# A change to a kernel

A Trainium2 kernel in raw Bass. Each change is traced through the code before it is run; then its result is given, and at the end why.

## The inputs

The reference program's inputs, by name, type and shape:

~~~text
x: float32 [8192, 128]
adj: int32 [8192, 8192]
L1_gnn_W: float32 [128, 128]
L1_gnn_a: float32 [256, 1]
L2_gnn_W: float32 [128, 128]
L2_gnn_a: float32 [256, 1]
L3_gnn_W: float32 [128, 128]
L3_gnn_a: float32 [256]
~~~

## The kernel

This version passes the check below. Parts that the changes do not touch are left out, as marked.

~~~python
from contextlib import ExitStack
import concourse.bass as bass
from concourse import mybir
F32 = mybir.dt.float32
BF16 = mybir.dt.bfloat16
FP8 = mybir.dt.float8e4
I32 = mybir.dt.int32
U32 = mybir.dt.uint32
U8 = mybir.dt.uint8
U16 = mybir.dt.uint16
ALU = mybir.AluOpType
ACT = mybir.ActivationFunctionType
AXX = mybir.AxisListType.X
P = 128
N = 8192
F = 128
T = N // P
WORD = 16
WPG = P // WORD
# ... lines 20 to 25 stand in the diff
SIZES = (12, 3, 2, 2, 5)
GROUPS = len(SIZES)
FIRST = [sum(SIZES[:g]) for g in range(GROUPS)]
SURE = 2
HALF = SLOTS // 2
LATER = 2
SRT = (SLOTS + 7) // 8 * 8
CI = 512
NC = N // CI
# ... lines 35 to 39 left out
PW = N // PIECES
# ... lines 41 to 63 left out
def hold(eng, sem, value):
    eng.wait_ge(sem, value)
    if not isinstance(value, int):
        eng.sem_inc(SPARE[0], 1)
# ... lines 68 to 82 left out
class Steps:
    def __init__(self, eng, sem, base=0):
        self.eng, self.sem, self.base, self.n = eng, sem, base, 0
    def did(self, ins):
        self.n += 1
        ins.then_inc(self.sem, 1)
    def settle(self):
        if self.base + self.n > 0:
            self.eng.wait_ge(self.sem, self.base + self.n)
    def do(self, ins):
        self.did(ins)
        self.settle()
class Tally:
    def __init__(self, eng, sem, start=0):
        self.eng, self.sem, self.n = eng, sem, 0
# ... lines 98 to 102 left out
    def did(self, ins):
        self.n += 1
        ins.then_inc(self.sem, 1)
    def settle(self):
        n, self.n = self.n, 0
        self.wait(n)
    def do(self, ins):
# ... lines 110 to 116 stand in the diff
        adjb = sb("adjb", [P, PIECES, PW], I32)
        stage = sb("stage", [P, 2, T, CI], FP8)
        lone = sb("lone", [P, 2, 2, CI], FP8)
        top = sb("top", [P, 2, CI], F32)
        merged = sb("merged", [P, CI], F32)
# ... lines 122 to 127 stand in the diff
        many_high = sb("many_high", [P, DEEP - 1, MORE], F32)
        srt = sb("srt", [P, SRT], F32)
        bit = sb("bit", [P, SRT], I32)
        base = sb("base", [P, SRT], I32)
        pad = sb("pad", [P, SRT], F32)
        junk = sb("junk", [P, T], F32)
        idx = sb("idx", [P, 2, SRT], U32)
        need = sb("need", [P, 2, 4], BF16)
        need_i = sb("need_i", [1, 2, 4], I32)
        missed = sb("missed", [P, 1], F32)
        missed_all = sb("missed_all", [P, 1], F32)
        flag = sb("flag", [P, 1], I32)
        ones = sb("ones", [P, 1], BF16)
        tp = [ctx.enter_context(nc.psum_tensor(f"tp{i}", [P, TRB, P], BF16)) for i in range(2)]
        tally = ctx.enter_context(nc.psum_tensor("tally", [P, T, COLS], F32))
        first_ps = ctx.enter_context(nc.psum_tensor("first_ps", [P, 2, CI], F32))
        sums = ctx.enter_context(nc.psum_tensor("sums", [P, 2, CI], F32))
        cnt, code_ps, before = tally[:, :, COLS - 1], tally[:, :, 0:WPG], tally[:, :, WPG:COLS - 1]
        turned_ps = tp[1][:, :, :].rearrange("p a b -> p (a b)").bitcast(F32)
        need_ps = tp[1][0:1, 0, 0:8].bitcast(F32)
        high = keys[:, 0:NW]
        low_half = adjb[:, :, :].bitcast(BF16).rearrange("p h (n two) -> p h n two", two=2)[:, :, :, 0]
        x_in = sem("x_in")
        x_copied = sem("x_copied")
        split = sem("split")
        low_ready = sem("low_ready")
        low_in = sem("low_in")
        adj_in = [sem(f"adj_in{h}") for h in range(PIECES)]
        transposed = sem("transposed")
# ... lines 157 to 162 stand in the diff
        need_made = sem("need_made")
        need_summed = sem("need_summed")
        need_in = sem("need_in")
        sums_ready = sem("sums_ready")
        sums_used = sem("sums_used")
        top_turned = sem("top_turned")
        top_merged = sem("top_merged")
# ... lines 170 to 173 left out
        idx_ready = sem("idx_ready")
# ... lines 175 to 188 left out
        block = ctx.enter_context(nc.Block())
        lim = xs[:, :, :, :].rearrange("p k t f -> p (k t f)").bitcast(F32)[:, 0:N]
        FJ = 32
        xb = stage[:, 0, :, :].rearrange("p a b -> p (a b)").bitcast(F32)[:, 0:FJ * F]
        fb_rows = stage[:, 1, :, :].rearrange("p a b -> p (a b)").bitcast(I32)
        tmp = adjb[:, :, :].rearrange("p h n -> p (h n)").bitcast(F32)[:, 0:FJ * F]
        @block.sync
        def _(sp):
            sp.dma_start(nm[:, :, :], x.rearrange("(t p) f -> p t f", p=P)).then_inc(x_in, 16)
            for h in range(PIECES):
                sp.dma_start(adjb[:, h, :], adj[0:P, h * PW:(h + 1) * PW]).then_inc(adj_in[h], 16)
            with sp.Fori(1, T) as t:
                for h in range(PIECES):
                    hold(sp, transposed, (t - 1) * 8 + (h + 1) * HT)
                    sp.dma_start(adjb[:, h, :], adj[bass.ds(t * P, P), h * PW:(h + 1) * PW]).then_inc(adj_in[h], 16)
            sp.wait_ge(flag_ready, 1)
            more = sp.value_load(flag[0:1, 0:1], min_val=0, max_val=1)
            with sp.If(more != 0):
                with sp.Fori(0, T) as t:
                    hold(sp, fb_adj_used, t + 1)
                    sp.dma_start(fb_rows, adj[bass.ds(t * P, P), :]).then_inc(fb_adj, 16)
                    with sp.Fori(0, N // FJ) as s:
                        hold(sp, fb_step, (t * (N // FJ) + s) * 3 + 1)
                        sp.dma_start(
                            xb, x[bass.ds(s * FJ, FJ), :].rearrange("j f -> (j f)").partition_broadcast(P),
# ... lines 214 to 222 stand in the diff
            extra = Tally(pool, low_in, 16)
            pool.sem_inc(blanked, 1)
            for free in (upper_free, lower_free, rest_free):
                pool.sem_inc(free, 1)
            def gather(k, first, number, done):
                for s in range(first, first + number):
                    pool.indirect_dma_start(ring[:, s, :], None, x_ext,
                                            bass.IndirectOffsetOnAxis(ap=idx[:, k, s:s + 1], axis=0)).then_inc(done, 16)
# ... lines 231 to 234 left out
            def tile(t, k, paced=True):
# ... lines 236 to 238 left out
                hold(pool, idx_ready, t + 1)
# ... lines 240 to 249 left out
                gather(k, FIRST[1], SIZES[1], low_in)
                pool.reg_add(extra.reg, extra.reg, 16 * SIZES[1])
                hold(pool, need_in, t + 1)
                for g in range(SURE, GROUPS):
                    rows = pool.value_load(need_i[0:1, k, g - SURE:g - SURE + 1], min_val=0, max_val=P)
                    with pool.If(rows != 0):
                        gather(k, FIRST[g], SIZES[g], low_in)
                        pool.reg_add(extra.reg, extra.reg, 16 * SIZES[g])
                    with pool.If(rows == 0):
                        nc.gpsimd.memset(ring[:, FIRST[g]:FIRST[g] + SIZES[g], :], -BIG).then_inc(blanked, 1)
# ... lines 260 to 262 left out
                tile(it * 2 + 1, 1)
            tile(T - 2, 0, False)
            tile(T - 1, 1, False)
            report()
            pool.wait_ge(missed_ready, 1)
            nc.gpsimd.partition_all_reduce(missed_all[:, :], missed[:, :], P, bass.bass_isa.ReduceOp.max).then_inc(missed_shared, 1)
# ... lines 269 to 278 stand in the diff
                            if quad > 0:
                                act.wait_ge(stage_out[q], quad * STORES * 16)
                        hold(act, transposed, t * 8 + e + 1)
                        nc.scalar.activation(stage[:, q, e * TRB:(e + 1) * TRB, k * P:(k + 1) * P],
                                             tp[e % 2][:, :, :].bitcast(U16), ACT.Sign, saturate=False).then_inc(evacuated, 1)
                    if e == 0 and needs:
# ... lines 285 to 290 left out
            def store(quad, piece):
# ... lines 292 to 294 left out
                rows = mask_t[quad, :, piece * g * CI:(piece + 1) * g * CI]
# ... lines 296 to 309 left out
        def _(pe):
            pe.wait_ge(split, 5)
            def turn(t, e):
# ... lines 313 to 315 left out
                for i in range(TRB):
                    j = (e * TRB + i) * P
                    last = nc.tensor.transpose(tp[e % 2][:, i, :], low_half[:, j // PW, j % PW:j % PW + P], ident_b[:, :])
                last.then_inc(transposed, 1)
            def rows_in_need(s, k, turns):
                hold(pe, evacuated, (s + 2) * 8 + 2 if turns else T * 8 + 2)
                hold(pe, need_made, s + 1)
                nc.tensor.matmul(need_ps, ones[:, :], need[:, k % 2, :], start=True, stop=True).then_inc(need_summed, 1)
            def count(q, k, e):
                for g in range(e * TRB, (e + 1) * TRB):
                    last = nc.tensor.matmul(tally[:, g, :], stage[:, q, g, k * P:(k + 1) * P], powers[:, :], start=True, stop=True)
                return last
            def firsts_of(p, q, n):
                hold(pe, lone_made, p)
                for a in range(2):
                    last = nc.tensor.matmul(first_ps[:, a, :], firsts[:, :], stage[:, q, 2 * n + a, :], start=True, stop=True)
# ... lines 332 to 339 left out
            def turn_top(quad):
                hold(pe, top_merged, quad + 1)
                for k in range(TC):
                    last = nc.tensor.transpose(turned_ps[:, k * P:(k + 1) * P], merged[:, k * P:(k + 1) * P], ident[:, :])
                last.then_inc(top_turned, 1)
            def phase(t, q, k, turns=True, needs=True, quad=None, tops=True):
                for e in range(8):
# ... lines 347 to 370 left out
                    elif k == TC - 1 and e == 7:
                        hold(pe, evacuated, t * 8 + 8 + 2)
                        for a in range(2):
                            last = nc.tensor.matmul(first_ps[:, a, :], firsts[:, :], stage[:, q, a, :], start=True, stop=True)
                        last.then_inc(first_made, 1)
                    if turns and e >= 2:
# ... lines 377 to 381 left out
                        if e == 7:
                            last.then_inc(counted, 1)
# ... lines 384 to 394 left out
        @block.vector
        def _(dve):
            dve.sem_inc(sums_used, 1)
            dve.sem_inc(cnt_used, 1)
            steps = Steps(dve, dve_step)
            side = Steps(dve, side_step)
# ... lines 401 to 406 stand in the diff
                nc.vector.tensor_copy(xs[:, k, :, :], nm[:, :, :]).then_inc(split, 1)
                dve.wait_ge(split, 2 * k + 1)
                if k < 2:
                    nc.vector.tensor_tensor(out=nm[:, :, :], in0=nm[:, :, :], in1=xs[:, k, :, :], op=ALU.subtract).then_inc(split, 1)
                    dve.wait_ge(split, 2 * k + 2)
            dve.wait_ge(low_in, 16)
            def pair(p, n):
                hold(dve, sums_ready, p + 1)
                if n == 0:
                    nc.vector.tensor_copy(top[:, :, :], sums[:, :, :]).then_inc(sums_used, 1)
                else:
                    nc.vector.tensor_tensor(out=top[:, :, :], in0=top[:, :, :], in1=sums[:, :, :], op=ALU.max).then_inc(sums_used, 1)
            def larger(to, first, second, number):
                tree.settle()
                return nc.vector.tensor_tensor(out=ring[:, to:to + number, :], in0=ring[:, first:first + number, :],
                                               in1=ring[:, second:second + number, :], op=ALU.max)
            def into(s, first, second):
                tree.settle()
                one = lambda i: nm[:, bass.ds(s, 1), :] if i is None else ring[:, i:i + 1, :]
                return nc.vector.tensor_tensor(out=nm[:, bass.ds(s, 1), :], in0=one(first), in1=one(second), op=ALU.max)
            def merge(quad):
                hold(dve, sums_used, (quad + 1) * (T // 2) + 1)
                nc.vector.tensor_tensor(out=merged[:, :], in0=top[:, 0, :], in1=top[:, 1, :], op=ALU.max).then_inc(top_merged, 1)
            def take_top(quad):
                hold(dve, top_turned, quad + 1)
                tiles = nm[:, bass.ds(quad * TC, TC), :].rearrange("p k f -> p (k f)")
                nc.vector.tensor_tensor(out=tiles, in0=tiles, in1=turned_ps, op=ALU.max).then_inc(top_used, 1)
            def phase(t, k, extracts=True, finishes=True, quad=None, tops=True):
# ... lines 435 to 438 left out
                def bits(ap):
                    return ap.bitcast(I32)
# ... lines 441 to 443 left out
                x, y = codes[:, :], many[:, :]
                by_group = lambda ap: ap.rearrange("p (g w) -> p g w", w=WPG)
                if tops:
                    merge(quad - 1)
                if finishes:
                    hold(dve, gathered, (old + 1) * 16 * SIZES[0])
# ... lines 450 to 456 stand in the diff
                    hold(dve, top_merged, quad)
                step(0)
                if tops:
                    take_top(quad - 1)
# ... lines 461 to 470 stand in the diff
                    side.settle()
                    side.did(nc.vector.tensor_reduce(due[:, bass.ds(s, 1)], junk[:, :], axis=AXX, op=ALU.add))
                step(1)
                if extracts:
                    steps.settle()
                    side.settle()
                    nc.vector.tensor_tensor(out=by_group(x), in0=code_ps, in1=by_group(high), op=ALU.subtract).then_inc(cnt_used, 1)
                if finishes:
                    into(old, 0, 2).then_inc(lower_free, 1)
                if extracts:
                    hold(dve, cnt_used, s + 2)
                    steps.do(nc.vector.tensor_scalar(bits(high), bits(x), EXPONENT, None, ALU.bitwise_and))
                    steps.did(nc.vector.tensor_tensor(out=x, in0=x, in1=high, op=ALU.subtract))
                step(2)
                if extracts:
                    steps.settle()
                    steps.did(nc.vector.tensor_tensor(out=bits(x), in0=bits(x), in1=code_no[:, :], op=ALU.bitwise_or))
                    side.did(nc.vector.tensor_tensor(out=bits(high), in0=bits(high), in1=code_no[:, :], op=ALU.bitwise_or))
                    steps.settle()
                    steps.did(nc.vector.max(out=y, in_=x))
                step(3)
                if extracts:
                    steps.settle()
                    steps.did(nc.vector.tensor_scalar(many_no[:, :], bits(y), NW - 1, None, ALU.bitwise_and))
# ... lines 495 to 497 left out
                if extracts:
                    steps.settle()
                    steps.did(nc.vector.tensor_tensor(out=bits(y), in0=bits(y), in1=many_no[:, :], op=ALU.bitwise_xor))
                if finishes:
                    tree.did(larger(h, h, h + h // 4, h // 4))
                for d in range(DEEP - 1):
                    if extracts:
                        steps.settle()
                        steps.did(nc.vector.tensor_scalar(bits(many_high[:, d, :]), bits(y), EXPONENT, None, ALU.bitwise_and))
# ... lines 507 to 512 left out
                    if extracts:
                        steps.settle()
                        if d + 1 < DEEP - 1:
                            steps.did(nc.vector.tensor_tensor(out=y, in0=y, in1=many_high[:, d, :], op=ALU.subtract))
                        side.did(nc.vector.tensor_tensor(out=bits(keys[:, NW + d * MORE:NW + (d + 1) * MORE]), in0=bits(many_high[:, d, :]), in1=many_no[:, :], op=ALU.bitwise_or))
                if finishes:
                    tree.settle()
                    hold(dve, lower_free, old + 2)
                    into(old, None, h).then_inc(rest_free, 1)
                if extracts:
                    side.settle()
                    steps.settle()
                    steps.did(nc.vector.max(out=srt[:, 0:8], in_=keys[:, :]))
                step(5)
                for r in range(1, SRT // 8):
                    if extracts:
                        steps.settle()
                        steps.did(nc.vector.match_replace(out=keys[:, :], in_to_replace=srt[:, 8 * r - 8:8 * r], in_values=keys[:, :], imm_value=0.0))
                        steps.settle()
                        steps.did(nc.vector.max(out=srt[:, 8 * r:8 * r + 8], in_=keys[:, :]))
# ... lines 533 to 549 stand in the diff
                phase(TC + k, k, quad=0, tops=False)
            for quad in range(2, NC):
                for k in range(TC):
                    phase(quad * TC + k, k, quad=quad - 1)
            for k in range(TC):
                phase(T + k, k, extracts=k < 1, finishes=k < 3, quad=NC - 1)
            dve.wait_ge(lower_free, T + 1)
            dve.wait_ge(rest_free, T + 1)
            merge(NC - 1)
            take_top(NC - 1)
# ... lines 560 to 566 stand in the diff
            nc.vector.tensor_reduce(missed[:, :], due[:, :], axis=AXX, op=ALU.max).then_inc(missed_ready, 1)
            dve.wait_ge(missed_shared, 1)
            nc.vector.tensor_copy(flag[:, :], missed_all[:, :]).then_inc(flag_ready, 1)
            dve.wait_ge(flag_ready, 1)
            for q in range(2):
                dve.wait_ge(stage_out[q], NC // 2 * STORES * 16)
            more = dve.value_load(flag[0:1, 0:1], min_val=0, max_val=1)
            with dve.If(more != 0):
                dve.sem_inc(fb_adj_used, 1)
                dve.sem_inc(fb_step, 1)
                chunks = N // FJ
                with dve.Fori(0, T) as t:
                    hold(dve, fb_adj, (t + 1) * 16)
                    nc.vector.tensor_scalar(lim, fb_rows, 0.0, 2.0, ALU.not_equal, ALU.mult).then_inc(nm_done, 1)
                    hold(dve, nm_done, t * 3 + 1)
                    nc.vector.tensor_scalar(lim, lim, -1.0, BIG, ALU.add, ALU.mult).then_inc(nm_done, 1)
                    nc.vector.memset(ring[:, 0, :], -BIG).then_inc(nm_done, 1)
                    hold(dve, nm_done, t * 3 + 3)
                    with dve.Fori(0, chunks) as s:
                        n = (t * chunks + s) * 3 + 1
                        hold(dve, fb_x, (t * chunks + s + 1) * 16)
                        nc.vector.tensor_tensor(
                            out=tmp.rearrange("p (j f) -> p j f", f=F), in0=xb.rearrange("p (j f) -> p j f", f=F),
                            in1=lim[:, bass.ds(s * FJ, FJ)].unsqueeze(2).to_broadcast([P, FJ, F]), op=ALU.min).then_inc(fb_step, 1)
                        hold(dve, fb_step, n + 1)
                        nc.vector.tensor_reduce(ring[:, 1, :], tmp.rearrange("p (j f) -> p f j", f=F), axis=AXX, op=ALU.max).then_inc(fb_step, 1)
# ... lines 593 to 595 left out
                    nc.vector.tensor_copy(nm[:, bass.ds(t, 1), :].rearrange("p o f -> p (o f)"), ring[:, 0, :]).then_inc(fb_adj_used, 1)
                    hold(dve, fb_adj_used, t + 2)
def first_norm(nc, x, X, deg, has, stats):
    with ExitStack() as ctx:
        sem = SEMS[0]
        bn = ctx.enter_context(nc.sbuf_tensor("bn0", [P, T, 6], F32))
        xin = ctx.enter_context(nc.sbuf_tensor("xin", [P, T, F], F32))
        x_in, step, bn_done, ag_done = sem("x_again"), sem("step0"), sem("bn_done"), sem("ag_done")
        block = ctx.enter_context(nc.Block())
# ... lines 605 to 608 left out
        def _(dve):
            s = Steps(dve, step)
            s.do(nc.vector.tensor_scalar(has[:, :], deg[:, :], 1.0, None, ALU.min))
            s.do(nc.vector.tensor_tensor(out=X[:, :, :], in0=X[:, :, :], in1=has[:, :].unsqueeze(2).to_broadcast([P, T, F]), op=ALU.mult))
            dve.wait_ge(x_in, 16)
            s.do(nc.vector.tensor_tensor(out=X[:, :, :], in0=X[:, :, :], in1=xin[:, :, :], op=ALU.add))
            for t in range(T):
                nc.vector.bn_stats(bn[:, t, :], X[:, t, :]).then_inc(bn_done, 1)
            dve.wait_ge(bn_done, T)
            for t in range(T):
                nc.vector.bn_aggr(stats[:, t, :], bn[:, t, :]).then_inc(ag_done, 1)
            dve.wait_ge(ag_done, T)
def attention_layer(nc, layer, W, a_src, a_dst, mask_t, X, has, stats, rstd, ident, lastrow, nhd, dest, out=None):
    cut, fresh = layer == 1, layer <= 2
    with ExitStack() as ctx:
        sb = lambda n, s, d: ctx.enter_context(nc.sbuf_tensor(f"{n}_{layer}", s, d))
        names = [0]
        def sem(n):
            names[0] += 1
            return SEMS[0](f"{n}_{layer}")
        XT = sb("XT", [P, N], F32)
# ... lines 630 to 659 left out
        banks = [ctx.enter_context(nc.psum_tensor(f"bank{i}_{layer}", [P, 512], F32)) for i in range(8)]
        m = sb("m", [P, 2, T, CI], FP8)
        mask_in = [[sem(f"mask_in{b}{k}") for k in range(4)] for b in range(2)]
        def load_mask(sp, c, b, k):
            src = mask_t[bass.ds(c, 1), :, :].rearrange("c p (t n) -> p (c t) n", n=CI)
            sp.dma_start(m[:, b, k * QJ:(k + 1) * QJ, :].bitcast(U8), src[:, k * QJ:(k + 1) * QJ, :]).then_inc(mask_in[b][k], 16)
        with ExitStack() as pctx:
            psem = lambda n: SEMS[0](f"{n}_{layer}")
            if cut:
                B = pctx.enter_context(nc.sbuf_tensor("B_1", [P, T], F32))
                low = pctx.enter_context(nc.sbuf_tensor("low_1", [P, 1], F32))
                rest = pctx.enter_context(nc.sbuf_tensor("rest_1", [P, T], F32))
# ... lines 672 to 677 left out
            block = pctx.enter_context(nc.Block())
# ... lines 679 to 688 left out
            def _(pool):
                pool.wait_ge(dm_sb, 1)
                nc.gpsimd.partition_all_reduce(D[:, 0:1 + cut], dm[:, 0:1 + cut], P, bass.bass_isa.ReduceOp.max).then_inc(d_all, 1)
            @block.tensor
            def _(pe):
                def weights():
                    pe.wait_ge(w_in, 48)
                    nc.tensor.transpose(banks[4][:, 0:P], Wn[:, :], ident[:, :]).then_inc(wt_ps, 1)
# ... lines 697 to 707 left out
                for g in range(NG):
# ... lines 709 to 712 left out
                    for k in range(4):
                        last = nc.tensor.transpose(banks[g % 4][:, k * P:(k + 1) * P], X[:, 4 * g + k, :], ident[:, :])
# ... lines 715 to 726 left out
            def _(act):
                nc.scalar.preload_act_table_set(LN_EXP)
                if fresh:
                    act.wait_ge(eps_made, 1)
                    nc.scalar.activation(rstd[:, :], stats[:, :, 1], ACT.Ln, bias=epsc[:, 0:1]).then_inc(rstd_made, 1)
                    act.wait_ge(rstd_made, 1)
                    nc.scalar.activation(rstd[:, :], rstd[:, :], ACT.Exp, scale=-0.5).then_inc(rstd_made, 1)
# ... lines 734 to 737 left out
                nc.scalar.activation(E[:, :], sdh[:, :, 1], ACT.Exp, bias=nb[:, 0:1], scale=0.8).then_inc(egb, 1)
                nc.scalar.activation(G[:, :], sdh[:, :, 1], ACT.Exp, bias=nb[:, 1:2], scale=0.2).then_inc(egb, 1)
                if cut:
                    nc.scalar.activation(B[:, :], sdh[:, :, 1], ACT.Exp, bias=nb[:, 2:3]).then_inc(egb, 1)
                    nc.scalar.activation(qcol[:, :], zcol[:, :], ACT.Exp, scale=-0.8).then_inc(egb, 1)
            @block.vector
            def _(dve):
                s = Steps(dve, step)
                if not cut:
                    s.do(nc.vector.tensor_tensor(out=cm[:, :], in0=ident[:, :], in1=lastrow[:, :], op=ALU.subtract))
# ... lines 748 to 750 left out
                if fresh:
                    dve.wait_ge(rstd_made, 2)
                    for g in range(T // NORM):
                        at = slice(g * NORM, (g + 1) * NORM)
                        wide = lambda ap: ap.unsqueeze(2).to_broadcast([P, NORM, F])
                        s.do(nc.vector.tensor_tensor(out=X[:, at, :], in0=X[:, at, :], in1=wide(stats[:, at, 0]), op=ALU.subtract))
                        nc.vector.tensor_tensor(out=X[:, at, :], in0=X[:, at, :], in1=wide(rstd[:, at]), op=ALU.mult).then_inc(x_ready, 1)
# ... lines 758 to 767 left out
                if not cut:
                    dve.wait_ge(ev, NG)
                    s.do(nc.vector.tensor_reduce(zc[:, :], XT[:, :], axis=AXX, op=ALU.add))
                    s.do(nc.vector.tensor_scalar(zc[:, :], zc[:, :], 1.0 / N, None, ALU.mult))
# ... lines 772 to 774 left out
                if cut:
                    s.did(nc.vector.tensor_reduce(dm[:, 1:2], sdh[:, :, 0:2], axis=mybir.AxisListType.XY, op=ALU.max))
                    s.do(nc.vector.tensor_reduce(low[:, :], sdh[:, :, 0:2], axis=mybir.AxisListType.XY, op=ALU.min))
                    s.do(nc.vector.tensor_scalar(low[:, :], low[:, :], -1.0, None, ALU.mult))
                    s.do(nc.vector.tensor_tensor(out=dm[:, 1:2], in0=dm[:, 1:2], in1=low[:, :], op=ALU.max))
                nc.vector.tensor_reduce(dm[:, 0:1], sdh[:, :, 1], axis=AXX, op=ALU.max).then_inc(dm_sb, 1)
                dve.wait_ge(d_all, 1)
                for k, r in enumerate((-0.8, -0.2, -1.0)):
                    s.did(nc.vector.tensor_scalar(nb[:, k:k + 1], D[:, 0:1], r, None, ALU.mult))
                if cut:
                    s.did(nc.vector.tensor_scalar(zcol[:, :], sdh[:, :, 0], D[:, 0:1], 0.0, ALU.add, ALU.max))
                s.settle()
                dve.sem_inc(nb_sb, 1)
                dve.wait_ge(egb, 4 if cut else 2)
                if cut:
                    s.do(nc.vector.tensor_scalar(steep[:, :], D[:, 1:2], 2.5 / STEEP, TINY, ALU.mult, ALU.add))
                    s.do(nc.vector.reciprocal(steep[:, :], steep[:, :]))
                    s.do(nc.vector.tensor_scalar(offset[:, :], sdh[:, :, 1], steep[:, 0:1], -STEEP, ALU.mult, ALU.add))
                    s.did(nc.vector.tensor_scalar(lift[:, :], ident[:, :], STEEP, None, ALU.mult))
# ... lines 794 to 888 left out
        def _(sp):
            def store(c):
                hold(sp, x_normed, (c + 1) * TC)
                col = bass.ds(c * TC, TC)
                sp.dma_start(out.rearrange("(t p) f -> p t f", p=P)[:, col, :], X[:, col, :]).then_inc(out_written, 16)
# ... lines 894 to 904 left out
        if cut:
            @block.gpsimd
            def _(pool):
                chain_steps = Tally(pool, chain)
                def next_parts(c):
                    nc.gpsimd.tensor_copy(now[:, :, :], colparts[:, bass.ds(c * TC, TC), :]).then_inc(now_made, 1)
                def next_rowq(c):
                    nc.gpsimd.tensor_copy(rowq[:, :, :], qz[:, bass.ds(c * TC, TC), :]).then_inc(rowq_made, 1)
                next_rowq(0)
                next_parts(0)
                def chunk(c, b):
# ... lines 916 to 925 left out
                    nc.gpsimd.tensor_copy(xt[:, :], XT[:, bass.ds(c * CI, CI)]).then_inc(xt_made, 1)
# ... lines 927 to 929 left out
        else:
            @block.gpsimd
            def _(pool):
                def load(c, b):
                    pool.dma_start(nhc[0:1, b, :], nhd[:, bass.ds(c * CI, CI)]).then_inc(nh_in[b], 16)
# ... lines 935 to 941 left out
        def _(pe):
            def row_terms(c):
                if cut and (not isinstance(c, int) or c > 0):
                    hold(pe, th_done, c)
                nc.tensor.matmul(row_bank[:, :], Urep[:, :], XT[:, bass.ds(c * CI, CI)], start=True, stop=True).then_inc(z_ps, 1)
# ... lines 947 to 1049 left out
        def _(act):
# ... lines 1051 to 1057 left out
            def spread(c):
                hold(act, mv_made, (c + 1) * TC)
                nc.scalar.activation(rs[:, :], mv[:, :, 1], ACT.Ln, bias=epsc[:, 0:1]).then_inc(rs_made, 1)
                hold(act, rs_made, c * 2 + 1)
                nc.scalar.activation(rs[:, :], rs[:, :], ACT.Exp, scale=-0.5).then_inc(rs_made, 1)
            def chunk(c, b, first):
                hold(act, q_used, c + 1)
                hold(act, z_ps, c + 1)
                nc.scalar.activation(z[:, b, :], banks[7][:, :], ACT.Relu, bias=D[:, 0:1]).then_inc(z_made, 1)
                hold(act, z_made, c + 1)
                nc.scalar.activation(qb[:, b, :], z[:, b, :], ACT.Exp, scale=-0.8).then_inc(q_ready, 1)
# ... lines 1069 to 1072 left out
            def row_values(c, b):
# ... lines 1074 to 1077 left out
                nc.scalar.activation(qb[:, b, :], row_bank[:, :], ACT.Relu, bias=D[:, 0:1]).then_inc(z_made, 1)
                hold(act, z_made, c + 1)
                nc.scalar.activation(qb[:, b, :], qb[:, b, :], ACT.Exp, scale=-0.8).then_inc(q_ready, 1)
# ... lines 1081 to 1083 left out
            def limits(c, b, expo_of=None):
                nc.scalar.preload_act_table_set(STEPS_SET)
                for j in range(T):
# ... lines 1087 to 1092 left out
                    nc.scalar.activation(above[:, j % AR, :], lift_ps[j % 2][:, :], ACT.Sigmoid, bias=offset[:, j:j + 1], saturate=False).then_inc(g_made, 1)
# ... lines 1094 to 1101 left out
                nc.scalar.activation(bsum[:, :], den3[:, :, 0], ACT.Copy, scale=THR, bias=TINY).then_inc(bsum_made, 1)
                hold(act, bsum_made, c + 1)
                for k in range(TC):
                    nc.scalar.activation(logs[:, k:k + 1], den3[:, k, 1:2], ACT.Ln, bias=bsum[:, k:k + 1], scale=rowq[:, k, 0:1]).then_inc(ln_done, 1)
                hold(act, ln_done, (c + 1) * TC)
                for k in range(TC):
                    nc.scalar.activation(over[:, k:k + 1], logs[:, k:k + 1], ACT.Relu, bias=rowq[:, k, 1:2], scale=-4.0).then_inc(over_made, 1)
                nc.scalar.activation(part8[:, :], logs[:, :], ACT.Copy, scale=0.8).then_inc(over_made, 1)
                hold(act, over_made, (c + 1) * (TC + 1))
                for k in range(TC):
                    nc.scalar.activation(limit[:, k:k + 1], over[:, k:k + 1], ACT.Exp, bias=part8[:, k:k + 1], scale=-0.8).then_inc(limit_made, 1)
# ... lines 1113 to 1145 left out
        def _(dve):
# ... lines 1147 to 1158 left out
            def ratio_step(c, b, k):
# ... lines 1160 to 1164 left out
                else:
                    nc.vector.tensor_tensor(out=ratio[:, b, :], in0=den3[:, :, 2], in1=safe[:, :], op=ALU.mult).then_inc(ratio_made, 1)
            def post(c, b):
# ... lines 1168 to 1172 left out
                if cut:
                    hold(dve, ratio_made, c + 2)
                    hold(dve, xw_made, c + 1)
                    for k in range(TC):
                        s.did(nc.vector.scalar_tensor_tensor(out=hp[:, k, :], in0=hb[0][:, k * F:(k + 1) * F], scalar=ratio[:, b, k:k + 1],
                                                             in1=hp[:, k, :], op0=ALU.mult, op1=ALU.add))
                    s.settle()
                else:
                    for k in range(2):
                        s.did(nc.vector.reciprocal(rd[:, 2 * k:2 * k + 2], hb[k][:, :].rearrange("p (a n) -> p a n", a=2)[:, :, F]))
                    s.settle()
                    for k in range(2):
                        s.did(nc.vector.tensor_tensor(out=hp[:, 2 * k:2 * k + 2, :], in0=hb[k][:, :].rearrange("p (a n) -> p a n", a=2)[:, :, 0:F],
                                                      in1=rd[:, 2 * k:2 * k + 2].unsqueeze(2).to_broadcast([P, 2, F]), op=ALU.mult))
                    s.settle()
                dve.sem_inc(post_used, 1)
                nc.vector.tensor_scalar(ex, hp[:, :, :], 0.0, None, ALU.min).then_inc(mn_done, 1)
            def post_rest(c, b):
# ... lines 1191 to 1194 left out
                s.do(nc.vector.scalar_tensor_tensor(out=hp[:, :, :], in0=hp[:, :, :], scalar=0.0, in1=ex, op0=ALU.max, op1=ALU.add))
                xc = X[:, bass.ds(c * TC, TC), :]
                s.do(nc.vector.scalar_tensor_tensor(out=xc, in0=hp[:, :, :], scalar=-1.0, in1=xc, op0=ALU.add, op1=ALU.add))
                if cut:
                    dve.sem_inc(num_used, 1)
                for k in range(TC):
                    last = nc.vector.bn_stats(bn[:, k, :], X[:, bass.ds(c * TC + k, 1), :].rearrange("p o f -> p (o f)"))
# ... lines 1202 to 1204 left out
                if cut:
                    hold(dve, mv_made, (c + 1) * TC)
                    s.do(nc.vector.tensor_copy(stats[:, bass.ds(c * TC, TC), :], mv[:, :, :]))
            def standardise(c):
                hold(dve, rs_made, c * 2 + 2)
                hold(dve, mv_made, (c + 1) * TC)
                for k in range(TC):
                    xk = X[:, bass.ds(c * TC + k, 1), :].rearrange("p o f -> p (o f)")
                    nc.vector.tensor_scalar(xk, xk, mv[:, k, 0:1], rs[:, k:k + 1], ALU.subtract, ALU.mult).then_inc(x_normed, 1)
            def weigh(i):
                at = slice(i * GXP, (i + 1) * GXP)
                wide = F if cut else F - 1
                nc.vector.tensor_tensor(out=GX[:, at, 0:wide], in0=X[:, at, 0:wide], in1=G[:, at].unsqueeze(2).to_broadcast([P, GXP, wide]), op=ALU.mult).then_inc(gx_made, 1)
                if not cut:
                    nc.vector.tensor_copy(GX[:, at, F - 1], G[:, at]).then_inc(gx_made, 1)
            def chunk(c, b, first, last_chunk=False):
# ... lines 1221 to 1225 left out
                if cut:
                    hold(dve, th_done, c + 1)
                    def keep(j):
                        if j % QJ == 0:
                            hold(dve, mask_in[b][j // QJ], wait_of(c, b))
                        nc.vector.scalar_tensor_tensor(out=u[:, j % 4, :], in0=theta[:, b, :], scalar=E[:, j:j + 1], in1=m[:, b, j, :],
                                                       op0=ALU.is_le, op1=ALU.mult, saturate=False).then_inc(u_made, 1)
                    keep(0)
                    for j in range(T):
# ... lines 1235 to 1240 left out
                        nc.vector.scalar_tensor_tensor(out=w[:, j % WR, :], in0=q, scalar=E[:, j:j + 1], in1=u[:, j % 4, :],
                                                       op0=ALU.max, op1=ALU.mult).then_inc(w_made, 1)
# ... lines 1243 to 1246 left out
                else:
                    for j in range(T):
# ... lines 1249 to 1253 left out
                        nc.vector.scalar_tensor_tensor(out=w[:, j % WR, :], in0=q, scalar=E[:, j:j + 1], in1=m[:, b, j, :],
                                                       op0=ALU.max, op1=ALU.mult).then_inc(w_made, 1)
# ... lines 1256 to 1271 left out
def program(nc, x, adj, W1, a1, W2, a2, W3, a3, out):
    mask_t = nc.dram_tensor("mask_t", [NC, P, T * CI], U8, kind="Internal").ap()
    x_ext = nc.dram_tensor("x_ext", [N + P, F], F32, kind="Internal").ap()
    nhd = nc.dram_tensor("nhd", [1, N], F32, kind="Internal").ap()
    with ExitStack() as ctx:
        SPARE[:] = [ctx.enter_context(nc.semaphore("spare"))]
        sb = lambda n, s, d: ctx.enter_context(nc.sbuf_tensor(n, s, d))
        X = sb("X", [P, T, F], F32)
        ident = sb("ident", [P, P], F32)
        lastrow = sb("lastrow", [P, P], F32)
        deg = sb("deg", [P, T], F32)
        has = sb("has", [P, T], F32)
        stats = sb("stats", [P, T, 2], F32)
        rstd = sb("rstd", [P, T], F32)
        sel = sb("sel", [P, 3, 1], F32)
        with Phase(nc), ExitStack() as c0:
            sb0 = lambda n, s, d: c0.enter_context(nc.sbuf_tensor(n, s, d))
            ident_b = sb0("ident_b", [P, P], BF16)
# ... lines 1290 to 1301 stand in the diff
                def _(pool):
                    s = Steps(pool, made)
                    s.do(nc.gpsimd.memset(ident[:, :], 0.0))
# ... lines 1305 to 1311 stand in the diff
                    s.do(nc.gpsimd.affine_select(out=power_f, in_=power_f, compare_op=ALU.is_ge, fill=0.0, base=WORD - 1, pattern=[[WORD, WPG]], channel_multiplier=-1))
                    s.do(nc.gpsimd.iota(code_no[:, :], pattern=[[1, NW]], base=0, channel_multiplier=0))
                    s.do(nc.gpsimd.memset(earlier[:, :], 1.0))
                    s.do(nc.gpsimd.affine_select(out=earlier[:, :], in_=earlier[:, :], compare_op=ALU.is_ge, fill=0.0, base=WORD - 1, pattern=[[WORD, WPG - 1]], channel_multiplier=-1))
                    s.do(nc.gpsimd.memset(firsts_f[:, :, :], -1.0))
                    for op, fill, base, pattern, sign in (
                            (ALU.is_ge, 0.0, -1, [[-WORD, WPG], [-1, WORD]], 1),
                            (ALU.is_ge, 0.0, WORD - 1, [[WORD, WPG], [0, WORD]], -1),
# ... lines 1320 to 1326 stand in the diff
                        for at in range(0, P, 32):
                            for r in rows:
                                s.do(nc.gpsimd.affine_select(out=sel[:, k, :], in_=sel[:, k, :], compare_op=ALU.not_equal, fill=1.0, base=-(at + r), pattern=[[0, 1]], channel_multiplier=1))
                @block.vector
                def _(dve):
                    dve.wait_ge(made, 5)
                    nc.vector.tensor_copy(ident_b[:, :], ident[:, :]).then_inc(used, 1)
                    nc.vector.tensor_scalar(power_i[:, :], power_i[:, :], 23, None, ALU.logical_shift_left).then_inc(used, 1)
                    dve.wait_ge(made, 7)
                    nc.vector.tensor_copy(powers[:, 0:WPG], power_i[:, :].bitcast(F32)).then_inc(again, 1)
                    nc.vector.memset(powers[:, COLS - 1:COLS], 1.0).then_inc(again, 1)
                    dve.wait_ge(made, 10)
                    nc.vector.tensor_copy(powers[:, WPG:COLS - 1], earlier[:, :]).then_inc(again, 1)
# ... lines 1340 to 1350 stand in the diff
            nhT = c2.enter_context(nc.sbuf_tensor("nhT", [T, P], F32))
            tps = c2.enter_context(nc.psum_tensor("tps", [T, P], F32))
            a, b, c, d = (SEMS[0](n) for n in ("nh_a", "nh_b", "nh_c", "nh_d"))
            block = c2.enter_context(nc.Block())
            @block.vector
            def _(dve):
                nc.vector.tensor_scalar(nohas[:, :], has[:, :], -1.0, 1.0, ALU.mult, ALU.add).then_inc(a, 1)
# ... lines 1358 to 1360 left out
            def _(pe):
                pe.wait_ge(a, 1)
                nc.tensor.transpose(tps[:, :], nohas[:, :], ident[:, :]).then_inc(b, 1)
# ... lines 1364 to 1372 left out
        with Phase(nc):
            attention_layer(nc, 1, W1, a1[0:F, :], a1[F:2 * F, :], mask_t, X, has, stats, rstd, ident, lastrow, nhd, dest)
        with Phase(nc):
            attention_layer(nc, 2, W2, a2[0:F, :], a2[F:2 * F, :], mask_t, X, has, stats, rstd, ident, lastrow, nhd, dest)
        with Phase(nc):
            attention_layer(nc, 3, W3, a3[F:2 * F, :], a3[0:F, :], mask_t, X, has, stats, rstd, ident, lastrow, nhd, dest, out)
_INS = ["x", "adj", "L1_gnn_W", "L1_gnn_a", "L2_gnn_W", "L2_gnn_a", "L3_gnn_W", "L3_gnn_a"]
def kernel(**inputs):
# ... lines 1381 to 1391 left out
    out = nc.dram_tensor("out", (N, F), F32, kind="ExternalOutput").ap()
# ... lines 1393 to 1395 left out
~~~

## The check

Each version is built for the chip and then run in the instruction-level simulator with its race detector on. The run must end, and the outputs must be finite and agree with the reference within bounds. A version can fail by a data race, a semaphore race, a deadlock, NaN or inf, wrong values, a read of memory that it has not written, or a refusal by the build. The simulator fills memory that was never written with NaN and refuses most reads of bytes that still belong to an earlier tile.

## Change 1, to the kernel above

~~~diff
--- before.py
+++ after.py
@@ -20,6 +20,7 @@
 COLS = 2 * WPG
 NW = N // WORD
 EXPONENT = 0x7F800000
+TOP_BIT = 2.0 ** WORD
 MORE = 8
 DEEP = 4
 SLOTS = 24
@@ -110,7 +111,7 @@
         self.did(ins)
         self.settle()
 def neighbour_max(nc, x, adj, mask_t, x_ext, nm, deg, consts):
-    ident_b, ident, powers, code_no, firsts, blank, found, due = consts
+    ident_b, ident, powers, code_no, firsts, row_no, found, due = consts
     with ExitStack() as ctx:
         sb = lambda n, s, d: ctx.enter_context(nc.sbuf_tensor(n, s, d))
         sem = SEMS[0]
@@ -122,6 +123,8 @@
         ring = sb("ring", [P, SLOTS, F], F32)
         xs = sb("xs", [P, 3, T, F], BF16)
         codes = sb("codes", [P, NW], F32)
+        opens = sb("opens", [P, T, WPG], F32)
+        top_bit = sb("top_bit", [P, 1], F32)
         keys = sb("keys", [P, NW + (DEEP - 1) * MORE], F32)
         many = sb("many", [P, MORE], F32)
         many_no = sb("many_no", [P, MORE], I32)
@@ -157,6 +160,8 @@
         evacuated = sem("evacuated")
         stage_out = [sem("stage_out0"), sem("stage_out1")]
         counted = sem("counted")
+        opens_made = sem("opens_made")
+        opens_free = sem("opens_free")
         cnt_used = sem("cnt_used")
         first_made = sem("first_made")
         lone_made = sem("lone_made")
@@ -214,9 +219,9 @@
                         ).then_inc(fb_x, 16)
         @block.gpsimd
         def _(pool):
-            pool.dma_start(x_ext[0:N, :], x).then_inc(x_copied, 16)
+            pool.dma_start(x_ext[P:P + N, :], x).then_inc(x_copied, 16)
             pool.wait_ge(low_ready, 1)
-            pool.dma_start(x_ext[N:N + P, :], top[:, 0, 0:F]).then_inc(low_in, 16)
+            pool.dma_start(x_ext[0:P, :], top[:, 0, 0:F]).then_inc(low_in, 16)
             pool.wait_ge(x_copied, 16)
             pool.wait_ge(low_in, 16)
             blanks = Tally(pool, blanked, 1)
@@ -269,10 +274,14 @@
         @block.scalar
         def _(act):
             act.sem_inc(evacuated, 2)
+            act.wait_ge(opens_free, 1)
             def lone_pair(p, b):
                 hold(act, first_made, p + 1)
                 nc.scalar.activation(lone[:, b, :, :], first_ps[:, :, :], ACT.Relu, saturate=False).then_inc(lone_made, 1)
             def phase(t, q, k, turn=True, needs=True, pairs=None, quad=None):
+                if 1 <= t <= T:
+                    act.wait_ge(counted, t)
+                    nc.scalar.activation(opens[:, :, 1:WPG], before, ACT.Relu, bias=top_bit[:, 0:1], scale=-TOP_BIT).then_inc(opens_made, 1)
                 for e in range(8):
                     if turn:
                         if k == 0 and e == 0:
@@ -401,6 +410,8 @@
             tree = Steps(dve, ring_step)
             nc.vector.memset(top[:, 0, 0:F], -BIG).then_inc(low_ready, 1)
             steps.do(nc.vector.memset(ones[:, :], 1.0))
+            steps.do(nc.vector.memset(opens[:, :, :], TOP_BIT))
+            nc.vector.memset(top_bit[:, :], TOP_BIT).then_inc(opens_free, 1)
             steps.do(nc.vector.memset(need[:, :, :], 0.0))
             dve.wait_ge(x_in, 16)
             for k in range(3):
@@ -450,7 +461,8 @@
                     larger(0, 0, h // 2, h // 2).then_inc(upper_free, 1)
                 if extracts:
                     hold(dve, counted, s + 1)
-                    steps.did(nc.vector.tensor_scalar(bits(by_group(high)), bits(code_ps), EXPONENT, None, ALU.bitwise_and))
+                    hold(dve, opens_made, s + 1)
+                    steps.did(nc.vector.tensor_tensor(out=bits(by_group(high)), in0=bits(code_ps), in1=bits(opens[:, :, :]), op=ALU.bitwise_and))
                     side.did(nc.vector.tensor_scalar(junk[:, :], cnt, -1.0, 0.0, ALU.add, ALU.max))
                     side.did(nc.vector.tensor_reduce(deg[:, bass.ds(s, 1)], cnt, axis=AXX, op=ALU.add))
                 if tops:
@@ -461,10 +473,6 @@
                 if finishes:
                     hold(dve, upper_free, old + 2)
                     tree.did(larger(0, 0, h // 4, h // 4))
-                if extracts:
-                    steps.settle()
-                    steps.did(nc.vector.scalar_tensor_tensor(out=by_group(high)[:, :, 1:WPG], in0=before, scalar=0.0, in1=by_group(high)[:, :, 1:WPG],
-                                                             op0=ALU.is_equal, op1=ALU.mult))
                 if finishes:
                     tree.did(larger(0, 0, 1, 1))
                 if extracts:
@@ -533,17 +541,16 @@
                     step(5 + r)
                 if extracts:
                     steps.settle()
-                    steps.did(nc.vector.tensor_scalar(pad[:, :], srt[:, :], 1.0, None, ALU.is_ge))
                     steps.did(nc.vector.tensor_scalar(bit[:, :], bits(srt[:, :]), 23, None, ALU.logical_shift_right))
                     steps.did(nc.vector.tensor_scalar(base[:, :], bits(srt[:, :]), NW - 1, 4, ALU.bitwise_and, ALU.logical_shift_left))
+                    side.did(nc.vector.tensor_scalar(pad[:, :], srt[:, :], 1.0, TOP_BIT, ALU.is_ge, ALU.mult))
                     steps.settle()
                     steps.did(nc.vector.tensor_tensor(out=base[:, :], in0=base[:, :], in1=bit[:, :], op=ALU.add))
-                    nc.vector.tensor_copy(need[:, (k + 1) % 2, 0:GROUPS - SURE], pad[:, FIRST[SURE]:FIRST[-1] + 1:SIZES[SURE]]).then_inc(need_made, 1)
+                    nc.vector.tensor_scalar(need[:, (k + 1) % 2, 0:GROUPS - SURE], srt[:, FIRST[SURE]:FIRST[-1] + 1:SIZES[SURE]], 1.0, None, ALU.is_ge).then_inc(need_made, 1)
+                    side.settle()
                     side.did(nc.vector.tensor_reduce(found[:, bass.ds(s, 1)], pad[:, 0:SLOTS], axis=AXX, op=ALU.add))
                     steps.settle()
-                    side.settle()
-                    steps.do(nc.vector.scalar_tensor_tensor(out=pad[:, :], in0=base[:, :], scalar=blank[:, 0:1], in1=pad[:, :], op0=ALU.add, op1=ALU.mult))
-                    nc.vector.tensor_scalar(idx[:, (k + 1) % 2, :], pad[:, :], blank[:, 1:2], None, ALU.add).then_inc(idx_ready, 1)
+                    nc.vector.scalar_tensor_tensor(out=idx[:, (k + 1) % 2, :], in0=pad[:, :], scalar=row_no[:, 0:1], in1=base[:, :], op0=ALU.max, op1=ALU.min).then_inc(idx_ready, 1)
             for t in range(1, TC):
                 phase(t, t, finishes=t >= 3)
             for k in range(TC):
@@ -560,7 +567,7 @@
             dve.wait_ge(top_used, NC)
             lowest = junk
             steps.do(nc.vector.tensor_reduce(lowest[:, :], nm[:, :, :], axis=AXX, op=ALU.min))
-            steps.did(nc.vector.tensor_tensor(out=due[:, :], in0=due[:, :], in1=found[:, :], op=ALU.not_equal))
+            steps.did(nc.vector.scalar_tensor_tensor(out=due[:, :], in0=due[:, :], scalar=TOP_BIT, in1=found[:, :], op0=ALU.mult, op1=ALU.not_equal))
             steps.do(nc.vector.scalar_tensor_tensor(out=lowest[:, :], in0=lowest[:, :], scalar=0.0, in1=deg[:, :], op0=ALU.is_le, op1=ALU.mult))
             steps.do(nc.vector.tensor_scalar(lowest[:, :], lowest[:, :], 1.0, None, ALU.min))
             steps.do(nc.vector.tensor_tensor(out=due[:, :], in0=due[:, :], in1=lowest[:, :], op=ALU.max))
@@ -1290,12 +1297,12 @@
             powers = sb0("powers", [P, COLS], BF16)
             code_no = sb0("code_no", [P, NW], I32)
             firsts = sb0("firsts", [P, P], BF16)
-            blank = sb0("blank", [P, 2], F32)
+            row_no = sb0("row_no", [P, 1], F32)
             with ExitStack() as c1:
                 power_i = c1.enter_context(nc.sbuf_tensor("power_i", [P, WPG], I32))
                 earlier = c1.enter_context(nc.sbuf_tensor("earlier", [P, WPG - 1], F32))
                 firsts_f = c1.enter_context(nc.sbuf_tensor("firsts_f", [P, WPG, WORD], F32))
-                blank_i = c1.enter_context(nc.sbuf_tensor("blank_i", [P, 1], I32))
+                row_i = c1.enter_context(nc.sbuf_tensor("row_i", [P, 1], I32))
                 made, used, again = (SEMS[0](n) for n in ("made", "used", "again"))
                 block = c1.enter_context(nc.Block())
                 @block.gpsimd
@@ -1305,7 +1312,7 @@
                     s.do(nc.gpsimd.affine_select(out=ident[:, :], in_=ident[:, :], compare_op=ALU.not_equal, fill=1.0, base=0, pattern=[[-1, P]], channel_multiplier=1))
                     s.do(nc.gpsimd.memset(lastrow[:, :], 0.0))
                     s.do(nc.gpsimd.affine_select(out=lastrow[:, :], in_=lastrow[:, :], compare_op=ALU.not_equal, fill=1.0, base=-(P - 1), pattern=[[0, P]], channel_multiplier=1))
-                    s.do(nc.gpsimd.iota(power_i[:, :], pattern=[[-WORD, WPG]], base=127, channel_multiplier=1))
+                    s.do(nc.gpsimd.iota(power_i[:, :], pattern=[[-WORD, WPG]], base=P, channel_multiplier=1))
                     pool.wait_ge(used, 2)
                     power_f = power_i[:, :].bitcast(F32)
                     s.do(nc.gpsimd.affine_select(out=power_f, in_=power_f, compare_op=ALU.is_ge, fill=0.0, base=0, pattern=[[-WORD, WPG]], channel_multiplier=1))
@@ -1320,7 +1327,7 @@
                             (ALU.is_ge, -1.0, 0, [[-WORD, WPG], [0, WORD]], 1),
                             (ALU.not_equal, 1.0, 0, [[-WORD, WPG], [-1, WORD]], 1)):
                         s.do(nc.gpsimd.affine_select(out=firsts_f[:, :, :], in_=firsts_f[:, :, :], compare_op=op, fill=fill, base=base, pattern=pattern, channel_multiplier=sign))
-                    s.do(nc.gpsimd.iota(blank_i[:, :], pattern=[[0, 1]], base=N, channel_multiplier=1))
+                    s.do(nc.gpsimd.iota(row_i[:, :], pattern=[[0, 1]], base=0, channel_multiplier=1))
                     s.do(nc.gpsimd.memset(sel[:, :, :], 0.0))
                     for k in range(3):
                         rows = range(3 * k, (3, 6, 7)[k])
@@ -1340,11 +1347,9 @@
                     dve.wait_ge(made, 15)
                     nc.vector.tensor_copy(firsts[:, :], firsts_f[:, :, :].rearrange("p w b -> p (w b)")).then_inc(again, 1)
                     dve.wait_ge(made, 16)
-                    nc.vector.tensor_copy(blank[:, 1:2], blank_i[:, :]).then_inc(again, 1)
+                    nc.vector.tensor_copy(row_no[:, :], row_i[:, :]).then_inc(again, 1)
                     dve.wait_ge(again, 5)
-                    nc.vector.tensor_scalar(blank[:, 0:1], blank[:, 1:2], -1.0, -127.0, ALU.mult, ALU.add).then_inc(again, 1)
-                    dve.wait_ge(again, 6)
-            neighbour_max(nc, x, adj, mask_t, x_ext, X, deg, (ident_b, ident, powers, code_no, firsts, blank, has, rstd))
+            neighbour_max(nc, x, adj, mask_t, x_ext, X, deg, (ident_b, ident, powers, code_no, firsts, row_no, has, rstd))
             first_norm(nc, x, X, deg, has, stats)
         with Phase(nc), ExitStack() as c2:
             nohas = c2.enter_context(nc.sbuf_tensor("nohas", [P, T], F32))
~~~

### Trace

1. The diff, hunk by hunk.
 - `TOP_BIT = 2.0 ** WORD` = 65536 is added.
 - `blank` becomes `row_no`, [P,1].
 - SBUF gains `opens` [P,64,8] F32 and `top_bit` [P,1]. Semaphores `opens_made` and `opens_free` are added.
 - `x_ext` now holds blanks in rows 0..127 and x in rows 128..8319.
 - ScalarE waits `opens_free`, and at phases 1..T writes `opens[:, :, 1:WPG]` from `before` (PSUM `tally`).
 - VectorE memsets both tiles. It makes `high` by one AND with `opens`, and the masking by `is_equal` goes.
 - The index tail is rewritten (`pad`, `need`, `found`, `idx`). The `due` comparison is scaled.
 - In setup, the iota base goes from 127 to 128, and `row_i` and `row_no` replace the blanks.

2. Space. Bytes per partition:
 - Outer tensors: X 32768, ident and lastrow 1024, deg/has/stats/rstd 1280, sel 12, sum 35084.
 - Constants: ident_b 256, powers 32, code_no 2048, firsts 256, row_no 4, running sum 37680.
 - adjb 32768, stage 65536, lone 2048, top 4096, merged 2048: 144176.
 - ring 12288, xs 49152, codes 2048, opens 2048, top_bit 4: 209716.
 - keys 2144, many and many_no 64, many_high 96, four SRT tiles 384: 212404.
 - junk 256, idx 192, need 16, need_i 32, three singles 12, ones 2: 212914.
 The Trainium skill's SBUF page gives 224 KiB less 16 KiB of descriptor scratch, about 208 KiB = 212992. The bare sum fits with 78 bytes over. Rounding each tile to 32 bytes would exceed that figure, but no printed line shows such rounding for these tensors. The place stays open as a risk.

3. First use of `opens`. `steps.do(memset(opens))` waits for its own completion, and then `memset(top_bit)` increments `opens_free`. ScalarE's `act.wait_ge(opens_free, 1)` therefore follows both writes. Column 0 is only ever written by that memset. VectorE needs neither ScalarE nor a DMA before these memsets, so the start cannot lock.

4. Is `opens` overwritten while it is read? Take t=1, s=0. ScalarE waits counted 1, writes, and increments opens_made to 1. VectorE holds counted 1 and opens_made 1, then the AND runs as `steps.did`. The `steps.settle()` before the subtraction into `x` covers it, and only that subtraction raises `cnt_used` to 2. PE's wait before counting the next tile is in left-out lines; the initial `sem_inc(cnt_used, 1)` and `hold(dve, cnt_used, s + 2)` give the numbering. For s=30 the value is 32 and for s=63 it is 65. If PE waits on that numbering, the same chain orders ScalarE's write at phase t+1 after VectorE's read at phase t.

5. Bank collisions on `tally`: 64*16*4 = 4096 bytes, two banks. ScalarE reads `before` after `counted`. VectorE's reads of `code_ps` and `cnt` all follow `hold(dve, opens_made, s + 1)`, so the two engines do not overlap. The `cnt` readers are on `side`, which is settled before the `cnt_used` instruction. PE's next write is tied to that same increment.

6. Could `act.wait_ge(counted, t)` at the head of phase t lock PE? It would, if tile t-1 were counted only after transposes t,2.. that need evacuations of tile t. PE's phase holds `evacuated, t*8+8+2` at k=3, e=7, which demands all of tile t, and then comes `if turns and e >= 2`, with `counted` at e=7. Were turn(t,7) after that hold, the passing version could not run, so the printed order suits counting tile t inside phase t. Counted then reaches t+1 there, before ScalarE's phase t+1. Lines 347 to 370 and 377 to 381 are left out, so this is a reading and no proof. VectorE's phase t-1 needs opens_made t-1, made at the head of ScalarE's phase t-1, so no cycle arises. The `if 1 <= t <= T` needs an integer t. The nearby `if quad > 0` already compares Python numbers, and T is included for s=63.

7. Do the codes survive the AND? The powers are now 2^(b+1), b=0..15, with exponent fields 128..143. 2^16 has field 143 = 10001111 in binary and a zero mantissa. Fields 128..143 are 1000xxxx, so the AND keeps the leading bit's field whole. Zero gives zero. `relu(65536 - 65536*before)` is 65536 for before 0, and 0 for 1 and up to 112. That equals the removed mask. Doubling all codes leaves the mantissa positions unchanged.

8. Indices. `bit` is 128+b and `base` is 16*word + 128 + b, at most 8176+143 = 8319, inside N+P = 8320 rows. For a valid slot, max(65536, row) then min with base gives base. For an empty slot, max(0, p) = p, and min with base gives something in 0..p, always a blank row. In `x_ext`, rows 0..127 are written from `top` = -BIG. The order holds by `low_in` and `x_copied`.

9. Tail order. `pad` is on `side`, settled before the reduce. `base` is settled by `steps.settle()` before `idx`. `need` reads columns 15, 17 and 19 of `srt`, which is three as before, after `srt` is settled. The final `idx` instruction reads `base` and `pad`, both rewritten one phase later on the same in-order queue, many waits afterwards. Found sums are at most 24*65536, exact, and `due*65536` is compared against them.

10. Operands. The AND has one PSUM input, one SBUF input and 4-byte types. ScalarE's bias is a [P,1] fp32 operand, and Relu sits with Sign among the filler functions of the sets. Neither breaks a rule.

11. Setup counts: five increments of `again` remain (two in powers, earlier, firsts, row_no), matching the wait of 5. `made` is unchanged.

12. The iota at p=127, w=0 gives 128+127 = 255, and 255<<23 is 0x7F800000, which is +inf. With base 127 it stopped at 254. The first `affine_select` keeps it, since 127 >= 0. The second has 15-127 < 0 and replaces it by 0.0. `powers` is copied after made 7, so no inf reaches it. A select does not multiply, so no NaN follows. An inf does stand in `power_f` for one instruction, and a check of every intermediate would see it.

13. Weighing. No race, wrong value or certain lock was found. The transient inf of step 12 is the strongest doubt, then the 78 bytes of step 2, then PE's unseen count order. The riskiest new access is ScalarE's read and write at phase t, closed by `hold(dve, opens_made, s + 1)` ahead of the settled `cnt_used`, given PE's unseen wait. The forecast is a narrow pass.

Verdict before the run: it passes the check (chance of passing: 62 in 100).

### Result

The version was refused by the build.

~~~text
AssertionError: ran out of SBUF while allocating tensor idx (dt.uint32[128, 2, 24]); need 192B, have 96B (base=229248, top=229344)
  line 1398, in kernel: program(nc, *args, out)
  line 1352, in program: neighbour_max(nc, x, adj, mask_t, x_ext, X, deg, (ident_b, ident, powers, code_no, firsts, row_no, has, rstd))
  line 137, in neighbour_max: idx = sb("idx", [P, 2, SRT], U32)
  line 116, in <lambda>: sb = lambda n, s, d: ctx.enter_context(nc.sbuf_tensor(n, s, d))
~~~

## Trying a fix

Step 2 came close to this fault: its bare sum left 78 bytes and its 32-byte rounding was kept only as a risk. The message shows that room has run out at `idx`, 192B against 96B. With six smaller tiles after it, rounded the same way, 384 bytes are wanted, so 288 must be freed.

~~~diff
--- before.py
+++ after.py
@@ -125,5 +125,4 @@
         codes = sb("codes", [P, NW], F32)
         opens = sb("opens", [P, T, WPG], F32)
-        top_bit = sb("top_bit", [P, 1], F32)
         keys = sb("keys", [P, NW + (DEEP - 1) * MORE], F32)
         many = sb("many", [P, MORE], F32)
@@ -131,8 +130,8 @@
         many_high = sb("many_high", [P, DEEP - 1, MORE], F32)
         srt = sb("srt", [P, SRT], F32)
-        bit = sb("bit", [P, SRT], I32)
+        bit = many_high[:, :, :].rearrange("p d n -> p (d n)").bitcast(I32)
         base = sb("base", [P, SRT], I32)
         pad = sb("pad", [P, SRT], F32)
-        junk = sb("junk", [P, T], F32)
+        junk = codes[:, 0:T]
         idx = sb("idx", [P, 2, SRT], U32)
         need = sb("need", [P, 2, 4], BF16)
@@ -282,5 +281,5 @@
                 if 1 <= t <= T:
                     act.wait_ge(counted, t)
-                    nc.scalar.activation(opens[:, :, 1:WPG], before, ACT.Relu, bias=top_bit[:, 0:1], scale=-TOP_BIT).then_inc(opens_made, 1)
+                    nc.scalar.activation(opens[:, :, 1:WPG], before, ACT.Relu, bias=opens[:, 0, 0:1], scale=-TOP_BIT).then_inc(opens_made, 1)
                 for e in range(8):
                     if turn:
@@ -412,5 +411,5 @@
             steps.do(nc.vector.memset(ones[:, :], 1.0))
             steps.do(nc.vector.memset(opens[:, :, :], TOP_BIT))
-            nc.vector.memset(top_bit[:, :], TOP_BIT).then_inc(opens_free, 1)
+            dve.sem_inc(opens_free, 1)
             steps.do(nc.vector.memset(need[:, :, :], 0.0))
             dve.wait_ge(x_in, 16)
~~~

Dropping `top_bit` and storing `junk` in `codes` frees 288 bytes; `bit` in `many_high` adds 96 spare. Settles separate the `junk` reduce from the write of `x`, and the last `many_high` reads from `bit`. Column 0 of `opens` stays 65536 and serves as the bias. The refusal came before any engine code was built, so a lock between `counted` and ScalarE, or an unseen order for `cnt_used`, may still show. A pass is somewhat more likely. Chance of passing: 68 in 100.

The patched version produced NaN or inf.

~~~text
NonfiniteError: power_i has 1 nonfinite elements, 0.09765625%
~~~

### A second try, on top of the first

The first fault is gone: the build now finds room and the run starts. The new message is another fault that it hid, the transient inf of step 12. `power_i` is [128, 8], so one of 1024 elements is the reported 0.09765625%. The change moved the iota to `base=P`. At partition 127, word 0, it yields 128 + 127 = 255, and the shift by 23 gives 0x7F800000, which the fp32 view `power_f` reads as inf before the selects remove it. The old base 127 stops at 254, a finite exponent field. A repair must keep that stage finite and still give `powers` the doubled values 2^(b+1), because `EXPONENT` is gone and the AND with 65536 needs fields 128 to 143. Doubling in the later copy to `powers`, after both selects, supplies both and adds no instruction.

~~~diff
--- before.py
+++ after.py
@@ -1312,5 +1312,5 @@
                     s.do(nc.gpsimd.memset(lastrow[:, :], 0.0))
                     s.do(nc.gpsimd.affine_select(out=lastrow[:, :], in_=lastrow[:, :], compare_op=ALU.not_equal, fill=1.0, base=-(P - 1), pattern=[[0, P]], channel_multiplier=1))
-                    s.do(nc.gpsimd.iota(power_i[:, :], pattern=[[-WORD, WPG]], base=P, channel_multiplier=1))
+                    s.do(nc.gpsimd.iota(power_i[:, :], pattern=[[-WORD, WPG]], base=127, channel_multiplier=1))
                     pool.wait_ge(used, 2)
                     power_f = power_i[:, :].bitcast(F32)
@@ -1340,5 +1340,5 @@
                     nc.vector.tensor_scalar(power_i[:, :], power_i[:, :], 23, None, ALU.logical_shift_left).then_inc(used, 1)
                     dve.wait_ge(made, 7)
-                    nc.vector.tensor_copy(powers[:, 0:WPG], power_i[:, :].bitcast(F32)).then_inc(again, 1)
+                    nc.vector.tensor_scalar(powers[:, 0:WPG], power_i[:, :].bitcast(F32), 2.0, None, ALU.mult).then_inc(again, 1)
                     nc.vector.memset(powers[:, COLS - 1:COLS], 1.0).then_inc(again, 1)
                     dve.wait_ge(made, 10)
~~~

After the selects only zeros and 2^0 to 2^15 remain; doubled, they are 2^1 to 2^16, exact in BF16, so the codes match what the change intended. Counts of `made`, `used` and `again` stay the same. The run stopped in the setup, so the main phases are still untested: the wait on `counted` at ScalarE's phase head and the shared `codes` and `many_high` bytes are the remaining risks. A pass is likelier than not. Chance of passing: 77 in 100.

The patched version passed the check.

The pass confirms that room is found and that the finite setup cures the second fault; no chip ran the patched version. The separate `top_bit`, `junk` and `bit` tiles are given up. Whether 288 bytes alone suffice was not tested, since the `bit` view freed 96 more. By the printed selects, the inf of the first try would have been replaced before `powers` was copied. The second patch therefore leaves `powers` with the values that the change intended, and what it mends is the check's complaint about `power_i`. That `codes` and `many_high` can be shared rests partly on left-out lines of VectorE's phase (435 to 438, 441 to 443, 495 to 497, 507 to 512), and that `opens` is not overwritten too early rests on PE's left-out wait. For both, the pass is the only evidence. Two slips: setup's engine blocks precede `neighbour_max`, so the refusal did not come "before any engine code was built"; and `EXPONENT` is not "gone", but still masks `many_high`.

## Why change 1 failed

The deciding rule is the message's own: a tensor must fit between `base` and `top`. Before the change `opens` and `top_bit` did not exist, and that left these lines their room. Counted over a 16384-byte scratch with 32-byte rounding, the printed tensors end 128 bytes short of the reported base; those bytes are not accounted for by printed lines. The reported top, 229344, is also 32 bytes below 16384 + 212992.

The second rule shows in the message of the first try, which names the intermediate `power_i`: an intermediate that a select reads as fp32 must be finite too, even one that the select or a later one replaces.

On a chip. The build refuses this version, so no program exists and nothing reaches a chip.

The trace in hindsight. Step 2 failed. Its bare sum of 212914 was right, but it accepted a 78-byte margin: "no printed line shows such rounding for these tensors". Absence of a line was taken as leave to fit, though the step had itself said that rounding would exceed the limit. Rounding adds 76 bytes for `sel`, `row_no` and `top_bit`, and 130 for `need`, `missed`, `missed_all`, `flag` and `ones`. That gives 213120, which is 128 above 212992 and 160 above what the reported top allows over the same scratch. The stop at `idx` also rests on the 128 bytes not accounted for above.

Step 12 found the inf and said which kind of check would see it; the second run bore that out. Step 13 named it the strongest doubt, yet forecast a narrow pass over two doubts that both proved real. The order of the two was not the slip: either one was enough to fail the version.

To carry over. When a change adds SBUF tensors and the bare total comes within a few hundred bytes of the limit, add the total again with every small tensor rounded up to 32 bytes. Treat a fit that survives only without rounding as a likely refusal. Under this check, treat an inf that stands for even one instruction as a likely failure too.
